# A change to a kernel

A Trainium2 kernel in raw Bass. Each change is traced through the code before it is run; then its result is given, and at the end why.

## The inputs

From the reference program:

~~~python
kernel_name = 'mk_macaron_d1_jaxref_r4_a65c74'
~~~

The reference program's inputs, by name, type and shape:

~~~text
L0_attn_x: float32 [8, 1024, 256]
L0_attn_gamma_h: float32 [256]
L0_attn_wq_h: float32 [256, 512]
L0_attn_wkv_h: float32 [256, 1024]
L0_attn_wo_h: float32 [512, 256]
L0_attn_ln_g: float32 [256]
L0_attn_ln_b: float32 [256]
L0_attn_wqkv_l: float32 [256, 1536]
L0_attn_wo_l: float32 [512, 256]
L0_attn_rt_q: float32 [256]
L0_attn_rt_kv: float32 [256]
L0_ffn_router_w: float32 [256, 8]
L0_ffn_router_b: float32 [8]
L0_ffn_W1: float32 [8, 256, 128]
L0_ffn_b1: float32 [8, 128]
L0_ffn_W2: float32 [8, 128, 256]
L0_ffn_b2: float32 [8, 256]
~~~

## The kernel

This version passes the check below. Parts that the changes do not touch are left out, as marked.

~~~python
from contextlib import ExitStack
import numpy as np
import concourse.bass as bass
from concourse import mybir
F32 = mybir.dt.float32
F32R = mybir.dt.float32r
BF16 = mybir.dt.bfloat16
U8 = mybir.dt.uint8
I32 = mybir.dt.int32
ALU = mybir.AluOpType
ACT = mybir.ActivationFunctionType
AX_X = mybir.AxisListType.X
P = 128
WIN = 64
KEYS = 4 * WIN
HALO = WIN
NSEL = 256
HEADS, DH = 8, 64
HP = HEADS // 2
# ... lines 20 to 22 left out
A_SLOTS, B_SLOTS = 8, 32
SLOTS = A_SLOTS + B_SLOTS
def build(nc, x_in, gamma_h, wq_h, wkv_h, wo_h, ln_g, ln_b, wqkv, wo_l, rt_q, rt_kv,
          router_w, router_b, w1, b1, w2, b2, out):
    pe, act, dve, pool, sp = nc.tensor, nc.scalar, nc.vector, nc.gpsimd, nc.sync
    ROWS, N, D = x_in.shape
    E, _, FF = w1.shape
    T = N // P
    C = D // P
    INNER = HEADS * DH
    HC = INNER // P
    TG = T // 2
    NG = TG * P
    ST = NSEL // P
# ... lines 37 to 43 stand in the diff
        def sem(name):
            return ctx.enter_context(nc.semaphore(name))
        base = -(-nc.sbuf_base // 64) * 64
        top = [base]
# ... lines 48 to 55 left out
        def sb(name, shape, dt=F32):
            name_of_last[0] = name
            size = int(np.prod(shape[1:])) * {BF16: 2, U8: 1}.get(dt, 4)
            return at(name, shape, dt, room(size))
        wqkv_s = [sb("wqkv_hi", [P, C, 3 * INNER], F32R), sb("wqkv_lo", [P, C, 3 * INNER], F32R)]
        wqh_s = sb("wqh", [P, C, INNER])
        wkvh_s = sb("wkvh", [P, C, 2 * INNER])
        wol_s = sb("wol", [P, HC, D])
        woh_s = sb("woh", [P, HC, D])
# ... lines 65 to 71 left out
        ident = sb("ident", [P, P])
# ... lines 73 to 76 left out
        mask = sb("mask", [P, 3, KEYS], BF16)
# ... lines 78 to 87 left out
        lrank = sb("lrank", [P, TG, E])
        l2nd = sb("l2nd", [P, TG, E])
        wt = sb("wt", [P, 2, TG])
        place_1 = sb("place_1", [P, TG, E])
# ... lines 92 to 99 stand in the diff
        xt = (at("xt_hi", [P, C, PADDED], F32R, xt_off), at("xt_lo", [P, C, PADDED], F32R, xt_off + C * PADDED * 4))
        seg = [xt_off + HALO * 4 + n * PADDED * 4 for n in range(4)]
        onehot = [[at(f"onehot{r}{h}", [P, TG, NSEL], F32R, seg[2 * r + h]) for h in range(2)] for r in range(2)]
        yr_off = room(2 * T * D * 4)
# ... lines 104 to 106 left out
        srow_off = room(2 * N * 4)
        srow = at("srow", [P, 2, N], F32, srow_off)
        z_row = at("z_row", [P, T, D], F32, srow_off)
        wst_off = x1_off
        n1, n2, n3, n4 = C * E * FF, E * D, C * 3 * INNER, C * E
        w1_st = at("w1_st", [P, C, E, FF], F32, yr_off)
        w2_st = at("w2_st", [P, E, D], F32, yr_off + n1 * 4)
        wqkv_st = at("wqkv_st", [P, C, 3 * INNER], F32, x1_off)
        rw_st = at("rw_st", [P, C, E], F32, y_off)
        b2_st = at("b2_st", [E, D], F32, y_off + 1024)
        iota_i = at("iota_i", [P, NSEL + ST], I32, y_off + 2048)
        z2 = top[0]
        qT = sb("qT", [P, HC, N])
        kT = sb("kT", [P, HC, PADDED])
# ... lines 121 to 127 stand in the diff
        rank_row = at("rank_row", [P, N], F32, hin_off)
        hq = sb("hq", [P, HC, NSEL])
        hk = sb("hk", [P, HC, NSEL])
        hv_off = room(ST * INNER * 4)
        hv = at("hv", [P, ST, INNER], F32, hv_off)
        junk = at("junk", [P, 2, N], U8, hv_off)
        sjunk = at("sjunk", [P, 2, D], U8, hv_off + 2 * N)
# ... lines 135 to 156 left out
        bank = [ctx.enter_context(nc.psum_tensor(f"bank{i}", [P, 512], F32)) for i in range(8)]
        def view(i, pattern, **kw):
            return bank[i][:, :].rearrange(pattern, **kw)
        s_const, s_small, s_late, s_wld = sem("const"), sem("small_ld"), sem("late_ld"), [sem(f"w_ld{i}") for i in range(5)]
        s_whi, s_wlo, s_wst, s_wback = sem("w_hi"), sem("w_lo"), sem("w_stored"), sem("w_back")
        s_gz = sem("gT_zero")
        s_ld = [sem(f"x_ld{i}") for i in range(3)]
        s_st = [sem(f"x_st{i}") for i in range(3)]
        s_rt, s_ex, s_gTh, s_gT = sem("route"), sem("exp2"), sem("gT_hi"), sem("gT_all")
        s_h, s_ge, s_hl, s_o, s_acc, s_ba = sem("hidden"), sem("gelu"), sem("h_lo"), sem("expert"), sem("acc"), sem("bias_acc")
        s_xhi, s_xlo = sem("xt_hi"), sem("xt_lo")
        s_bn = [sem(f"bn{i}") for i in range(3)]
        s_mv = [sem(f"mv_ready{i}") for i in range(3)]
        s_var = [sem(f"var{i}") for i in range(3)]
        s_rs = [sem(f"rs_ready{i}") for i in range(3)]
        s_rstd = [sem(f"rstd{i}") for i in range(3)]
        s_norm = [sem(f"normed{i}") for i in range(3)]
        s_full = sem("job_full")
        s_qkv, s_srow, s_rr, s_hin, s_hp = sem("qkv_left"), sem("srow_left"), sem("rank_row_left"), sem("hin"), sem("hp_left")
        s_ald = [sem(f"a_ld{i}") for i in range(2)]
        s_ast = [sem(f"a_st{i}") for i in range(2)]
# ... lines 178 to 184 stand in the diff
            own = [("gt", k, 0)] if s == 2 else [("bias", k, s - 6)] if s in (6, 7) else []
            return own + nxt
        def ffn_first(k):
            return [("T", k, 0), ("T", k, 1), ("lg", k, 0)]
        def items_of(b, a):
            if a < A_SLOTS:
                return (40 * (b - 1) + 32 + a, 10 * (b - 1) + 8 + a // HP, a % HP) if b > 0 else None
            return (40 * b + a - A_SLOTS, 10 * b + (a - A_SLOTS) // HP, (a - A_SLOTS) % HP) if b < ROWS else None
        def slots():
            for b in range(ROWS + 1):
                for a in range(SLOTS if b < ROWS else A_SLOTS):
                    yield b, a, 40 * (b - 1) + 32 + a
            for a in range(A_SLOTS, A_SLOTS + 12):
                yield ROWS, a, 40 * (ROWS - 1) + 32 + a
        def attn_jobs(b, a, j):
            jobs = []
            if a < A_SLOTS and b < ROWS:
                jobs += [("qkv", b, i) for i in range(3 * a, 3 * a + (4 if a == 7 else 3))]
            if a in (2, 3) and b > 0:
                jobs += [("rr", b - 1, a - 2)]
            s = a - A_SLOTS
            if 0 <= s < 4 and b < ROWS:
                jobs += [("srow", b, s)]
            if 6 <= s < 10 and b > 0:
                jobs += [("sc", b - 1, s - 6)]
            if b < ROWS:
                if s in (25, 26):
                    jobs += [("ga", b, s - 25)]
                if 27 <= s < 32:
# ... lines 214 to 223 stand in the diff
                return None, None
            b, i = divmod(j, 40)
            return 10 * b + i // HP, i % HP
        def heavy_tile(n):
            return n % 10 >= T
        def row_jobs0():
            return [("zt", 0, i) for i in range(4)]
        job_no = {}
        for k in range(GROUPS):
            for job in (ffn_first(0) if k == 0 else []):
                job_no[job] = len(job_no)
            for s in range(10):
                for job in ffn_jobs(k, s, GROUPS - 1):
                    job_no[job] = len(job_no)
        for job in row_jobs0():
            job_no[job] = len(job_no)
        for b_, a_, j_ in slots():
            for job in attn_jobs(b_, a_, j_):
                job_no[job] = len(job_no)
        for k in range(GROUPS, 2 * GROUPS):
            for job in (ffn_first(GROUPS) if k == GROUPS else []):
                job_no[job] = len(job_no)
# ... lines 246 to 248 left out
        def jbank(job):
            return 6 + job_no[job] % 2
        job_in_order = list(job_no)
        def left(job):
# ... lines 253 to 259 left out
            if kind == "bias":
# ... lines 261 to 269 left out
            if kind == "ga":
                return s_hin, 2 * x + i + 1
            if kind == "hp":
# ... lines 273 to 280 stand in the diff
        TILES = 10 * ROWS
        def light_before(n):
            return n // 10 * T + min(n % 10, T)
# ... lines 284 to 297 left out
        def sp_program():
# ... lines 299 to 335 left out
            for b in range(ROWS):
                sp.wait_ge(s_x2, T * (b + 1))
# ... lines 338 to 341 left out
                if b == ROWS - 2:
                    sp.wait_ge(s_pv, 40 * (ROWS - 1) + 32)
# ... lines 344 to 352 left out
            for i in range(2):
                sp.wait_ge(s_ast[i], 16 * (ROWS // 2))
# ... lines 355 to 368 left out
        def pe_program():
# ... lines 370 to 373 left out
            def claim(job):
                if job_no[job] >= 2:
                    pe.wait_ge(*left(job_in_order[job_no[job] - 2]))
                return jbank(job)
            def ffn_turn(k, pr):
                pe.wait_ge(s_norm[0], 2 * k + pr + 1)
                tb = claim(("T", k, pr))
# ... lines 381 to 384 left out
                ins.then_inc(s_full)
            def ffn_logits(k):
                pe.wait_ge(s_xlo, 2 * k + 2)
                tb = claim(("lg", k, 0))
# ... lines 389 to 395 left out
                ins.then_inc(s_full)
            def ffn_gates(k):
                pe.wait_ge(s_rt, NR * (k + 1))
                tb = claim(("gt", k, 0))
                for j in range(TG):
                    ins = pe.transpose(bank[tb][0:E, j * P:(j + 1) * P], gate[:, k % 2, j, :], ident[:, :])
                ins.then_inc(s_full)
            def ffn_bias(k, pr):
                pe.wait_ge(s_gT, k + 1)
                tb = claim(("bias", k, pr))
                for j in range(2):
                    ins = pe.matmul(bank[tb][:, j * D:(j + 1) * D], gT[:, 2 * pr + j, :], b2_s[:, :], start=True, stop=True)
                ins.then_inc(s_full)
            def ffn_group(k, last):
                cols = HALO + (k % 2) * NG
                for s in range(10):
# ... lines 412 to 421 left out
                    if s >= 2:
                        i = E * k + s - 2
                        pe.wait_ge(s_hl, i + 1)
                        for pr in range(2):
                            ob = 2 + 2 * (i % 2) + pr
# ... lines 427 to 442 left out
            def z_turn(b, i):
                pe.wait_ge(s_norm[2], 4 * b + i + 1)
                tb = claim(("zt", b, i))
# ... lines 446 to 449 left out
                ins.then_inc(s_full)
            def project(b, i):
# ... lines 452 to 455 left out
                tb = claim(("qkv", b, i))
                for c in range(C):
                    if i < 16:
                        g, kind, ch = i // 8, i // 4 % 2, i % 4
# ... lines 460 to 466 left out
                ins.then_inc(s_full)
            def score_rows(b, i):
                r, h = i // 2, i % 2
                pe.wait_ge(s_dot, 2 * T * (b + 1))
                tb = claim(("srow", b, i))
                for j in range(4):
                    ins = pe.transpose(bank[tb][:, j * P:(j + 1) * P], scol[:, r, 4 * h + j:4 * h + j + 1].broadcast_to([P, P]), ident[:, :])
                ins.then_inc(s_full)
            def rank_rows(b, h):
                pe.wait_ge(s_rk, NRK * (b + 1))
                tb = claim(("rr", b, h))
                for j in range(4):
                    ins = pe.transpose(bank[tb][:, j * P:(j + 1) * P], rank[:, 0, 4 * h + j:4 * h + j + 1].broadcast_to([P, P]), ident[:, :])
                ins.then_inc(s_full)
            def gather(b, r):
                pe.wait_ge(s_oh, 2 * b + r + 1)
                pe.wait_ge(s_ylo, T * (b + 1))
                tb = claim(("ga", b, r))
# ... lines 485 to 489 left out
                ins.then_inc(s_full)
            def heavy_project(b, i):
# ... lines 492 to 495 left out
                tb = claim(("hp", b, i))
                if i < 4:
                    w = wqh_s if r == 0 else wkvh_s
                    for j in range(2):
                        ch = 2 * (i % 2) + j
                        for c in range(C):
                            ins = pe.matmul(bank[tb][:, j * NSEL:(j + 1) * NSEL], w[:, c, ch * P:(ch + 1) * P], hin[r][:, c, :],
                                            start=(c == 0), stop=(c == C - 1))
                else:
                    for c in range(C):
                        ins = pe.matmul(bank[tb][:, :], hin[1][:, c, (i - 4) * P:(i - 3) * P], wkvh_s[:, c, INNER:2 * INNER],
                                        start=(c == 0), stop=(c == C - 1))
                ins.then_inc(s_full)
            def scatter(b, pr):
                pe.wait_ge(s_rh, 4 * b + pr + 1)
                pe.wait_ge(s_hol, ST * (b + 1))
                tb = claim(("sc", b, pr))
                for j in range(2):
                    for kk in range(ST):
                        for n in range(2):
# ... lines 516 to 523 stand in the diff
                if t < T:
                    if t == 0 and hp == 0:
                        pe.wait_ge(*left(("qkv", b, 24)))
                        pe.wait_ge(*left(("qkv", b, 23)))
                        if b == 0:
                            pe.wait_ge(s_halo, 2)
# ... lines 530 to 575 stand in the diff
                pe.wait_ge(s_oT, n + 1)
                tb = claim(("op", n, 0))
                w = woh_s if heavy_tile(n) else wol_s
                for ch in range(HC):
                    ins = pe.matmul(bank[tb][:, 0:D], oT_s[:, ch, :], w[:, ch, :], start=(ch == 0), stop=(ch == HC - 1))
                ins.then_inc(s_full)
            def job(kind, x, i):
                if kind == "qkv":
                    project(x, i)
                elif kind == "srow":
                    score_rows(x, i)
                elif kind == "rr":
                    rank_rows(x, i)
                elif kind == "ga":
                    gather(x, i)
                elif kind == "hp":
                    heavy_project(x, i)
                elif kind == "sc":
# ... lines 594 to 601 stand in the diff
            pe.wait_ge(s_wlo, 1)
            for pr in range(2):
                ffn_turn(0, pr)
            ffn_logits(0)
            pe.wait_ge(s_wlo, 6)
            for k in range(GROUPS):
                ffn_group(k, GROUPS - 1)
            for i in range(4):
                z_turn(0, i)
            for b, a, j in slots():
# ... lines 612 to 627 stand in the diff
                ffn_turn(GROUPS, pr)
            ffn_logits(GROUPS)
            pe.wait_ge(s_wback, 16 * 5)
            for k in range(GROUPS, 2 * GROUPS):
                ffn_group(k, 2 * GROUPS - 1)
        def act_program():
            def split(dst, src, ld, zero=False):
                act.wait_ge(*ld)
                act.activation(dst, src, ACT.Copy).then_inc(s_whi)
            def ffn_norm(k):
                act.wait_ge(s_rstd[0], k + 1)
                act.wait_ge(s_ld[k % 3], 16 * (k // 3 + 1))
                for q in range(TG):
                    if q % 2 == 0 and k != 0 and k != GROUPS:
                        act.wait_ge(s_full, job_no["T", k - 1, q // 2] + 1)
                    ins = act.activation(y_t[:, q, :], xb[k % 3][:, q, :], ACT.Identity, bias=stat[0]["nm"][:, q:q + 1], scale=stat[0]["rs"][:, q:q + 1])
                    if q % 2:
                        ins.then_inc(s_norm[0])
            def ffn_hi(k, pr):
                job = ("T", k, pr)
                act.wait_ge(s_full, job_no[job] + 1)
# ... lines 649 to 651 left out
                act.activation(xt[0][:, :, col:col + 2 * P], view(jbank(job), "p (c n) -> p c n", c=C), ACT.Copy).then_inc(s_xhi)
            def ffn_gates(k):
                job = ("gt", k, 0)
                act.wait_ge(s_full, job_no[job] + 1)
                if k % GROUPS > 0:
                    act.wait_ge(s_full, job_no["bias", k - 1, 1] + 1)
                gp = view(jbank(job), "p (t n) -> p t n", t=TG)[0:E]
                act.activation(gT[0:E, :, :], gp, ACT.Copy)
                act.activation(gT[64:64 + E, :, :], gp, ACT.Copy).then_inc(s_gTh)
            def ffn_gelu(i):
# ... lines 662 to 665 left out
                act.activation(hh[i % NH][:, :], bank[i % 2][:, :], ACT.Gelu, bias=b1_s[:, i % E:i % E + 1]).then_inc(s_ge)
# ... lines 667 to 677 left out
            def attn_y(p):
# ... lines 679 to 684 left out
                for q in range(TG):
                    ins = act.activation(y_row[:, g * TG + q, :], x1[b % 2][:, g * TG + q, :], ACT.Identity,
                                         bias=stat[1]["nm"][:, q:q + 1], scale=stat[1]["rs"][:, q:q + 1])
                ins.then_inc(s_norm[1])
            def attn_z(p):
# ... lines 690 to 694 left out
                for q in range(TG):
                    ins = act.activation(z_row[:, g * TG + q, :], y_row[:, g * TG + q, :], ACT.Identity,
                                         bias=stat[2]["nm"][:, q:q + 1], scale=stat[2]["rs"][:, q:q + 1])
                    if q % 2:
                        ins.then_inc(s_norm[2])
            def attn_yr(b, t):
                if t == 0:
                    act.wait_ge(s_dot, 2 * T * (b + 1))
                    act.wait_ge(s_rn, 5 * 2 * (b + 1))
                    if b > 0:
                        act.wait_ge(s_full, job_no["ga", b - 1, 1] + 1)
                act.activation(yr[0][:, t, :], y_row[:, t, :], ACT.Copy, scale=rn[:, t // TG, t % TG:t % TG + 1]).then_inc(s_yhi)
            def evac(kind, x, i):
# ... lines 708 to 710 left out
                act.wait_ge(s_full, job_no[job] + 1)
                pv = bank[jbank(job)]
                if kind == "zt":
# ... lines 714 to 716 left out
                    if x > 0 and i == 0:
                        act.wait_ge(s_full, job_no["ga", x - 1, 1] + 1)
# ... lines 719 to 726 left out
                elif kind == "qkv":
# ... lines 728 to 731 left out
                    if i < 16:
                        g, kk, ch = i // 8, i // 4 % 2, i % 4
# ... lines 734 to 737 left out
                    else:
                        if i == 16 and x > 0:
                            act.wait_ge(s_pv, 40 * x - 8)
                        ins = act.activation(V[:, i - 16, :], pv[:, :], ACT.Copy)
                    ins.then_inc(s_qkv)
                elif kind == "srow":
                    if x > 0 and i == 0:
                        act.wait_ge(s_full, job_no["zt", x, 3] + 1)
                    act.activation(srow[:, i // 2, (i % 2) * 512:(i % 2 + 1) * 512], pv[:, :], ACT.Copy).then_inc(s_srow)
                elif kind == "rr":
                    if i == 0:
                        act.wait_ge(s_full, job_no["hp", x, 5] + 1)
                    act.activation(rank_row[:, i * 512:(i + 1) * 512], pv[:, :], ACT.Copy).then_inc(s_rr)
                elif kind == "ga":
                    if i == 0 and x > 0:
                        act.wait_ge(s_rh, 4 * x)
                    for c in range(C):
                        ins = act.activation(hin[i][:, c, :], pv[:, c * NSEL:(c + 1) * NSEL], ACT.Copy, scale=gam_s[:, c:c + 1])
                    ins.then_inc(s_hin)
                elif kind == "hp":
                    if i < 4:
                        dst = hq if i < 2 else hk
                        act.activation(dst[:, 2 * (i % 2):2 * (i % 2) + 2, :], view(jbank(job), "p (j n) -> p j n", j=2), ACT.Copy,
                                       scale=DH ** -0.5 if i < 2 else 1.0).then_inc(s_hp)
                    else:
# ... lines 763 to 773 stand in the diff
                        act.wait_ge(s_full, job_no["sc", x // 10 - 1, 3] + 1)
# ... lines 775 to 797 stand in the diff
            act.dma_start(gam_s[:, :], gamma_h.rearrange("(c p) -> p c", p=P), allow_slow_non_contiguous=True).then_inc(s_small, 16)
            act.dma_start(lng_s[:, :], ln_g.rearrange("(c p) -> p c", p=P), allow_slow_non_contiguous=True).then_inc(s_small, 16)
            act.dma_start(lnb_s[:, :], ln_b.rearrange("(c p) -> p c", p=P), allow_slow_non_contiguous=True).then_inc(s_small, 16)
            act.dma_start(rt_s[:, 0, :], rt_q.rearrange("(a n) -> a n", a=1).broadcast_to([P, D]), allow_slow_non_contiguous=True).then_inc(s_small, 16)
            act.dma_start(rt_s[:, 1, :], rt_kv.rearrange("(a n) -> a n", a=1).broadcast_to([P, D]), allow_slow_non_contiguous=True).then_inc(s_small, 16)
# ... lines 803 to 810 left out
            for at_ in (0, 32):
                act.activation(b2_s[at_:at_ + E, :], b2_st[:, :], ACT.Copy).then_inc(s_whi)
# ... lines 813 to 821 left out
            for i in range(4):
                evac("zt", 0, i)
            for b, a, j in slots():
# ... lines 825 to 838 stand in the diff
                if b + 1 < ROWS and s in (15, 17):
                    attn_y(2 * (b + 1) + (s - 15) // 2)
                if b + 1 < ROWS and s in (25, 27):
# ... lines 842 to 847 left out
        def dve_program():
            def stats(i, n, tiles):
                if n > 0:
                    dve.wait_ge(s_mv[i], n)
                for j, tile in enumerate(tiles):
# ... lines 853 to 872 left out
            def ffn_route(k):
# ... lines 874 to 876 left out
                dve.wait_ge(s_full, job_no[job] + 1)
                dve.tensor_tensor(lg[:, :, :], lgp[:, :, 0, :], rb_s[:, :].unsqueeze(1).broadcast_to([P, TG, E]), ALU.add).then_inc(s_rt)
                dve.wait_ge(s_rt, n + 1)
                dve.tensor_tensor(lg[:, :, :], lgp[:, :, 1, :], lg[:, :, :], ALU.add).then_inc(s_rt)
                dve.wait_ge(s_rt, n + 2)
                dve.tensor_reduce(lmax[:, :], lg[:, :, :], AX_X, ALU.max).then_inc(s_rt)
# ... lines 883 to 887 left out
                dve.tensor_tensor(cmp_e[:, :, :, :], cmp_e[:, :, :, :], lower_e[:, :, :].unsqueeze(1).broadcast_to([P, TG, E, E]), ALU.mult).then_inc(s_rt)
                dve.wait_ge(s_rt, n + 6)
                dve.tensor_tensor(cmp_g[:, :, :, :], cmp_g[:, :, :, :], cmp_e[:, :, :, :], ALU.add).then_inc(s_rt)
                dve.wait_ge(s_rt, n + 7)
                dve.tensor_reduce(lrank[:, :, :], cmp_g[:, :, :, :], AX_X, ALU.add).then_inc(s_rt)
                dve.wait_ge(s_rt, n + 8)
                dve.scalar_tensor_tensor(out=l2nd[:, :, :], in0=lrank[:, :, :], scalar=1.0, in1=lg[:, :, :], op0=ALU.is_equal, op1=ALU.mult).then_inc(s_rt)
                dve.wait_ge(s_rt, n + 9)
                dve.tensor_reduce(t2nd[:, :], l2nd[:, :, :], AX_X, ALU.add).then_inc(s_rt)
                dve.wait_ge(s_rt, n + 10)
                dve.tensor_tensor(t2nd[:, :], t2nd[:, :], lmax[:, :], ALU.subtract).then_inc(s_rt)
            def ffn_gate(k):
                n = NR * k
                dve.wait_ge(s_ex, k + 1)
                dve.tensor_scalar(wt[:, 0, :], t2nd[:, :], 1.0, 2.0, ALU.add, ALU.mult).then_inc(s_rt)
                dve.wait_ge(s_rt, n + 12)
                dve.reciprocal(wt[:, 0, :], wt[:, 0, :]).then_inc(s_rt)
                dve.wait_ge(s_rt, n + 13)
                dve.tensor_tensor(wt[:, 1, :], t2nd[:, :], wt[:, 0, :], ALU.mult).then_inc(s_rt)
                dve.wait_ge(s_rt, n + 14)
                w_of = [wt[:, i, :].unsqueeze(2).broadcast_to([P, TG, E]) for i in range(2)]
                dve.scalar_tensor_tensor(out=place_1[:, :, :], in0=lrank[:, :, :], scalar=1.0, in1=w_of[1], op0=ALU.is_equal, op1=ALU.mult).then_inc(s_rt)
                g = gate[:, k % 2, :, :]
                dve.scalar_tensor_tensor(out=g, in0=lrank[:, :, :], scalar=0.0, in1=w_of[0], op0=ALU.is_equal, op1=ALU.mult).then_inc(s_rt)
                dve.wait_ge(s_rt, n + 16)
                dve.tensor_tensor(g, g, place_1[:, :, :], ALU.add).then_inc(s_rt)
# ... lines 914 to 918 left out
            def ffn_acc(k, e):
# ... lines 920 to 922 left out
                for t in range(TG):
# ... lines 924 to 930 left out
                    ob = 2 + 2 * (i % 2) + t // 2
                    dve.scalar_tensor_tensor(out=x, in0=bank[ob][:, (t % 2) * D:(t % 2 + 1) * D], scalar=gate[:, k % 2, t, e:e + 1], in1=x,
                                             op0=ALU.mult, op1=ALU.add).then_inc(s_acc)
            def ffn_bias(k, pr):
                job = ("bias", k, pr)
                dve.wait_ge(s_full, job_no[job] + 1)
                dve.wait_ge(s_acc, 4 * (E * k + 4 + pr) + 2 * pr + 2)
                here = xb[k % 3][:, 2 * pr:2 * pr + 2, :]
                dve.tensor_tensor(here, view(jbank(job), "p (t n) -> p t n", t=2), here, ALU.add).then_inc(s_ba)
# ... lines 940 to 957 left out
            def split(dst, src, hi, n):
                dve.wait_ge(s_whi, n)
                dve.tensor_tensor(dst, src, hi.bitcast(F32), ALU.subtract).then_inc(s_wlo)
# ... lines 961 to 968 left out
            def dots(b, t):
                dve.wait_ge(s_norm[1], 2 * b + t // TG + 1)
                if t == 0 and b > 0:
                    dve.wait_ge(s_full, job_no["srow", b - 1, 3] + 1)
                    dve.wait_ge(s_rk, NRK * b)
                if t == 0:
                    dve.wait_ge(s_xll, 4 * b + 4)
                    if b > 1:
                        dve.wait_ge(s_full, job_no["sc", b - 2, 3] + 1)
                for r in range(2):
# ... lines 979 to 981 left out
                    dve.tensor_tensor_reduce(scj[:, :], y_row[:, t, :], rt_s[:, r, :], 1.0, 0.0, ALU.mult, ALU.add, scol[:, r, t:t + 1]).then_inc(s_dot)
            def yr_lo(b, t):
                dve.wait_ge(s_yhi, T * b + t + 1)
                dve.scalar_tensor_tensor(out=yr[1][:, t, :], in0=y_row[:, t, :], scalar=rn[:, t // TG, t % TG:t % TG + 1],
                                         in1=yr[0][:, t, :].bitcast(F32), op0=ALU.mult, op1=ALU.subtract).then_inc(s_ylo)
            def rank_piece(b, i):
                r, t, half = i // 16, i % 16 // 2, i % 2
                n = NRK * b
                if i == 0:
                    for q in (2, 3):
                        dve.wait_ge(*left(("srow", b, q)))
                    if b > 0:
                        dve.wait_ge(s_rk, n)
                        dve.wait_ge(s_pv, 40 * b)
                        dve.wait_ge(s_full, job_no["rr", b - 1, 1] + 1)
# ... lines 997 to 1002 left out
                if half == 0:
# ... lines 1004 to 1007 left out
                    if t > 0:
                        dve.tensor_scalar(jk[:, 0:t * P], srow[:, r, 0:t * P], s, 0.0, ALU.is_gt, ALU.add, accum_out=k4[:, 0:1]).then_inc(s_rk)
                    if t < T - 1:
                        dve.tensor_scalar(jk[:, (t + 1) * P:N], srow[:, r, (t + 1) * P:N], s, 0.0, ALU.is_ge, ALU.add, accum_out=k4[:, 1:2]).then_inc(s_rk)
                else:
                    dve.scalar_tensor_tensor(out=sj[:, 0:P], in0=srow[:, r, d], scalar=s, in1=later[:, :],
                                             op0=ALU.is_ge, op1=ALU.mult, accum_out=k4[:, 2:3]).then_inc(s_rk)
                    dve.scalar_tensor_tensor(out=sj[:, P:2 * P], in0=srow[:, r, d], scalar=s, in1=not_later[:, :],
                                             op0=ALU.is_gt, op1=ALU.mult, accum_out=k4[:, 3:4]).then_inc(s_rk)
                    if t == T - 1:
                        dve.wait_ge(s_rk, rank_count(b, r, t, 1))
                        dve.tensor_reduce(rank[:, r, :], rank4[:, r, :, :], AX_X, ALU.add).then_inc(s_rk)
            def one_hots(b, r):
                dve.wait_ge(s_rk, rank_count(b, r, T - 1, 1) + 1)
                dve.wait_ge(s_full, job_no["qkv", b, 24] + 1)
# ... lines 1023 to 1025 left out
            def rank_hots(b, pr):
                dve.wait_ge(*left(("rr", b, 1)))
                dve.wait_ge(*left(("rr", b, 0)))
                if pr >= 2:
                    dve.wait_ge(s_full, job_no["sc", b, pr - 2] + 1)
                elif b > 0:
                    dve.wait_ge(s_full, job_no["sc", b - 1, pr + 2] + 1)
                if b + 1 < ROWS:
                    dve.wait_ge(s_xll, 4 * (b + 1) + pr % 2 + 3)
                    dve.wait_ge(s_dot, 2 * T * (b + 2))
                for kk in range(ST):
                    ins = dve.tensor_scalar(rank_hot[pr % 2][:, kk, :], rank_row[:, pr * 2 * P:(pr + 1) * 2 * P], iota_col[:, kk:kk + 1], None, ALU.is_equal)
# ... lines 1038 to 1069 stand in the diff
                if kind == "sc":
                    dve.wait_ge(s_full, job_no[job] + 1)
                    dve.wait_ge(s_x2, T * (x + 1))
                    here = x1[x % 2][:, 2 * i:2 * i + 2, :]
                    dve.tensor_tensor(here, view(jbank(job), "p (t n) -> p t n", t=2), here, ALU.add).then_inc(s_sca)
                elif kind == "op" and not heavy_tile(x):
                    b, t = divmod(x, 10)
                    dve.wait_ge(s_full, job_no[job] + 1)
                    dve.tensor_tensor(x1[b % 2][:, t, :], pv[:, 0:D], x1[b % 2][:, t, :], ALU.add).then_inc(s_x2)
                elif kind == "op":
                    b, t = divmod(x, 10)
                    dve.wait_ge(s_hhi, ST * b + t - T + 1)
                    dve.tensor_tensor(ho[1][:, t - T, :], pv[:, 0:D], ho[0][:, t - T, :].bitcast(F32), ALU.subtract).then_inc(s_hol)
# ... lines 1083 to 1102 left out
            for b, a, j in slots():
                s = a - A_SLOTS
                if 0 <= j < 40 * ROWS:
                    maxima(b, a)
                if b < ROWS and s < 0:
# ... lines 1108 to 1116 stand in the diff
                    for i in rank_pieces(s):
                        rank_piece(b, i)
                    if 5 <= s < 13:
# ... lines 1120 to 1122 left out
                if b + 1 < ROWS:
# ... lines 1124 to 1134 left out
        def pool_program():
            def rstd(i, n, after):
                t = stat[i]
                pool.wait_ge(s_mv[i], n + 1)
                if n > 0:
                    pool.wait_ge(s_norm[i], after)
                    pool.wait_ge(s_rstd[i], n)
                pool.tensor_scalar(t["vt"][:, :], t["mv"][:, :, 1], LN_EPS, None, ALU.add).then_inc(s_var[i])
                pool.tensor_scalar(t["nm"][:, :], t["mv"][:, :, 0], -1.0, None, ALU.mult).then_inc(s_var[i])
                pool.wait_ge(s_var[i], 2 * n + 1)
                pool.tensor_tensor(t["rs"][:, :], t["vt"][:, :], minus_half[:, :], ALU.pow).then_inc(s_rs[i])
                pool.wait_ge(s_rs[i], n + 1)
                pool.wait_ge(s_var[i], 2 * n + 2)
                pool.tensor_tensor(t["nm"][:, :], t["nm"][:, :], t["rs"][:, :], ALU.mult).then_inc(s_rstd[i])
            def row_norm(p):
                b, g = divmod(p, 2)
                n, mv = rn[:, g, :], stat[2]["mv"]
                pool.wait_ge(s_mv[2], p + 1)
                if b > 0:
                    pool.wait_ge(s_yhi, T * b)
                    pool.wait_ge(s_ylo, T * b)
                pool.tensor_tensor(n, mv[:, :, 0], mv[:, :, 0], ALU.mult).then_inc(s_rn)
                pool.wait_ge(s_rn, 5 * p + 1)
                pool.tensor_tensor(n, n, mv[:, :, 1], ALU.add).then_inc(s_rn)
                pool.wait_ge(s_rn, 5 * p + 2)
                pool.tensor_scalar(n, n, float(D), NORM_MIN ** 2, ALU.mult, ALU.max).then_inc(s_rn)
                pool.wait_ge(s_rn, 5 * p + 3)
                pool.tensor_tensor(n, n, minus_half[:, :], ALU.pow).then_inc(s_rn)
                pool.wait_ge(s_rn, 5 * p + 4)
                pool.tensor_scalar(n, n, float(D) ** 0.5, None, ALU.mult).then_inc(s_rn)
# ... lines 1165 to 1167 left out
            def ffn_group(k, last):
                for s in range(10):
                    if s == 0 and k < last:
                        rstd(0, k + 1, 2 * k + 2)
# ... lines 1172 to 1175 left out
                    if s == 9 and k < last:
                        exp2nd(k + 1)
            def xl_lo(b, i):
                job = ("zt", b, i)
# ... lines 1180 to 1188 stand in the diff
            pool.memset(ident[:], 0.0).then_inc(s_const)
            pool.memset(later[:], 0.0).then_inc(s_const)
            pool.memset(not_later[:], 1.0).then_inc(s_const)
            pool.memset(lower_e[:], 1.0).then_inc(s_const)
            pool.memset(minus_half, -0.5).then_inc(s_const)
            pool.memset(euler, float(np.e)).then_inc(s_const)
            pool.memset(mask[:], 0.0).then_inc(s_const)
            for part in xt:
                pool.memset(part[:, :, 0:HALO].bitcast(F32), 0.0)
                pool.memset(part[:, :, HALO + N:PADDED].bitcast(F32), 0.0)
# ... lines 1199 to 1203 left out
            pool.affine_select(out=ident[:, :], in_=ident[:, :], compare_op=ALU.not_equal, fill=1.0, base=0, pattern=[[-1, P]], channel_multiplier=1).then_inc(s_const)
# ... lines 1205 to 1208 left out
            pool.memset(mask[0:WIN, :, 3 * WIN:KEYS], MASKED).then_inc(s_const)
            pool.wait_ge(s_const, 18)
            pool.memset(mask[0:WIN, 0, 0:WIN], MASKED).then_inc(s_const)
            pool.wait_ge(s_const, 19)
            pool.memset(mask[WIN:P, :, 0:WIN], MASKED).then_inc(s_const)
            pool.wait_ge(s_const, 20)
            pool.memset(mask[WIN:P, 2, 3 * WIN:KEYS], MASKED).then_inc(s_const)
            pool.wait_ge(s_const, CONST)
            rstd(0, 0, 0)
            exp2nd(0)
            for k in range(GROUPS):
                ffn_group(k, GROUPS - 1)
                if k in (12, 13):
                    rstd(1, k - 12, k - 12)
                if k in (14, 15):
                    rstd(2, k - 14, 2 * (k - 14))
                    row_norm(k - 14)
            for i in range(4):
                xl_lo(0, i)
            pool.wait_ge(s_o, 2 * E * GROUPS)
            pool.wait_ge(s_full, job_no["bias", GROUPS - 1, 1] + 1)
            for i in range(3):
                pool.wait_ge(s_st[i], 16 * ((GROUPS - 1 - i) // 3 + 1))
# ... lines 1232 to 1245 stand in the diff
            exp2nd(GROUPS)
            for k in range(GROUPS, 2 * GROUPS):
                ffn_group(k, 2 * GROUPS - 1)
        pe_program()
# ... lines 1250 to 1271 left out
~~~

## The check

Each version is built for the chip and then run in the instruction-level simulator with its race detector on. The run must end, and the outputs must be finite and agree with the reference within bounds. A version can fail by a data race, a semaphore race, a deadlock, NaN or inf, wrong values, a read of memory that it has not written, or a refusal by the build. The simulator fills memory that was never written with NaN and refuses most reads of bytes that still belong to an earlier tile. The race detector takes semaphore waits and drains, with what follows from them, as order. Queue order serves between TensorE's matmuls and transposes, except in the row-tile case below; on another engine it does not order a compute instruction's write after an earlier compute instruction's read, whatever the distance. It also counts as data races, when nothing orders them, two engines on one PSUM bank and 32-partition quadrant, reads included; two matmuls from different row tiles of one tiling mode into one bank and quadrant; and two Pool instructions in which different Q7 cores both read or both write the same 16 partitions, the cores being counted from each operand's start partition. A wait on an engine's compute instruction covers its earlier compute instructions. Most reads of SBUF or PSUM bytes last written under another tensor's name are refused, padding included.

## Change 1, to the kernel above

~~~diff
--- before.py
+++ after.py
@@ -37,7 +37,8 @@
     PADDED = N + 2 * HALO
     GROUPS = 2 * ROWS
     NH = 3
-    NP = 3
+    NP = 4
+    NS = 3
     assert FF == P and KEYS == NSEL and HC == 4 and TG == 4 and C == 2
     ctx = ExitStack()
     with ctx:
@@ -92,8 +93,8 @@
         t2nd = sb("t2nd", [P, TG])
         gate = sb("gate", [P, 2, TG, E])
         nmax = sb("nmax", [P, 4, 2])
-        den = sb("den", [P, 2, HEADS])
-        rden = sb("rden", [P, HEADS])
+        den = sb("den", [P, 4, 2])
+        rden = sb("rden", [P, 4, 2])
         x1_off = room(2 * T * D * 4)
         x1 = [at(f"x1_{i}", [P, T, D], F32, x1_off + i * T * D * 4) for i in range(2)]
         xt_off = room(2 * C * PADDED * 4)
@@ -121,7 +122,6 @@
         V = sb("V", [P, T + 1, INNER])
         prob = [sb(f"prob{i}", [P, 2, KEYS]) for i in range(NP)]
         probT = [sb(f"probT{i}", [P, 4, P]) for i in range(2)]
-        o_s = sb("o_s", [P, INNER])
         oT_s = sb("oT_s", [P, HC, P])
         hin_off = room(2 * C * NSEL * 4)
         hin = [at(f"hin{r}", [P, C, NSEL], F32, hin_off + r * C * NSEL * 4) for r in range(2)]
@@ -178,7 +178,7 @@
         s_rn, s_xlf, s_xll, s_halo = sem("rn_step"), sem("xl_f"), sem("xl_lo"), sem("halo")
         s_dot, s_yhi, s_ylo = sem("dot"), sem("yr_hi"), sem("yr_lo")
         s_sim, s_nm, s_soft, s_tp, s_pt, s_pv = sem("sim"), sem("nmax_ready"), sem("soft"), sem("probT_p"), sem("probT_s"), sem("pv")
-        s_rden, s_on, s_oT, s_x2, s_hhi, s_hol = sem("rden_ready"), sem("o_normed"), sem("oT_ready"), sem("x2"), sem("ho_hi_ready"), sem("ho_lo_ready")
+        s_rden, s_pn, s_oT, s_x2, s_hhi, s_hol = sem("rden_ready"), sem("prob_normed"), sem("oT_ready"), sem("x2"), sem("ho_hi_ready"), sem("ho_lo_ready")
         s_rk, s_oh, s_rh, s_sca = sem("rank_step"), sem("onehot_ready"), sem("rank_hot_ready"), sem("scatter_add")
         def ffn_jobs(k, s, last):
             nxt = [] if k == last else [("T", k + 1, 0)] if s == 3 else [("T", k + 1, 1)] if s == 4 else [("lg", k + 1, 0)] if s == 8 else []
@@ -214,10 +214,9 @@
                     if s > 27 and b + 1 < ROWS:
                         jobs += [("zt", b + 1, s - 28)]
                     jobs += [("hp", b, i) for i in ((0,), (1,), (2, 3), (4,), (5,))[s - 27]]
-            for back, kind in ((4, "ot"), (5, "op")):
-                n, hp = tile_at(j - back)
-                if n is not None and hp == HP - 1:
-                    jobs += [(kind, n, 0)]
+            n, hp = tile_at(j - 6)
+            if n is not None and hp == HP - 1:
+                jobs += [("op", n, 0)]
             return jobs
         def tile_at(j):
             if not 0 <= j < 40 * ROWS:
@@ -273,8 +272,6 @@
                 return s_hp, 6 * x + i + 1
             if kind == "sc":
                 return s_sca, 4 * x + i + 1
-            if kind == "ot":
-                return s_oT, x + 1
             return (s_hol, ST * (x // 10) + x % 10 - T + 1) if heavy_tile(x) else (s_x2, light_before(x + 1))
         NR = 17
         NRK = 1 + 2 * (4 * T - 2) + 2
@@ -516,8 +513,6 @@
                             ins = pe.matmul(bank[tb][:, j * D:(j + 1) * D], rank_hot[pr % 2][:, kk, j * P:(j + 1) * P], ho[n][:, kk, :],
                                             start=(kk == 0 and n == 0), stop=(kk == ST - 1 and n == 1))
                 ins.then_inc(s_full)
-            def head(hp, h):
-                return hp // 2 * 4 + hp % 2 + 2 * h
             def scores(b, a):
                 j, n, hp = items_of(b, a)
                 t = n % 10
@@ -530,46 +525,40 @@
                 elif t == T and hp == 0:
                     for i in (4, 5):
                         pe.wait_ge(*left(("hp", b - 1, i)))
-                if j >= 2:
-                    if heavy_tile(tile_at(j - 2)[0]):
-                        pe.wait_ge(s_soft, j - 1)
+                for h in range(2):
+                    g = 2 * j + h
+                    if g >= NS:
+                        if heavy_tile(tile_at((g - NS) // 2)[0]):
+                            pe.wait_ge(s_soft, g - NS + 1)
+                        else:
+                            pe.wait_ge(s_nm, g - NS + 1)
+                    hs = slice(h * DH, (h + 1) * DH)
+                    if t < T:
+                        ins = pe.matmul(bank[g % NS][:, 0:KEYS], qT[hs, hp, t * P:(t + 1) * P], kT[hs, hp, t * P:t * P + KEYS], start=True, stop=True)
                     else:
-                        pe.wait_ge(s_nm, j - 1)
-                sv = view(j % 2, "p (h k) -> p h k", h=2)
-                for h in range(2):
-                    hs, ch = slice(hp % 2 * DH, (hp % 2 + 1) * DH), head(hp, h) // 2
-                    if t < T:
-                        ins = pe.matmul(sv[:, h, :], qT[hs, ch, t * P:(t + 1) * P], kT[hs, ch, t * P:t * P + KEYS], start=True, stop=True)
-                    else:
-                        ins = pe.matmul(sv[:, h, :], hq[hs, ch, (t - T) * P:(t - T + 1) * P], hk[hs, ch, :], start=True, stop=True)
-                ins.then_inc(s_sim)
+                        ins = pe.matmul(bank[g % NS][:, 0:KEYS], hq[hs, hp, (t - T) * P:(t - T + 1) * P], hk[hs, hp, :], start=True, stop=True)
+                    ins.then_inc(s_sim)
             def turn(j):
-                pe.wait_ge(s_soft, j + 1)
+                pe.wait_ge(s_pn, j + 1)
                 if j >= 2:
                     pe.wait_ge(s_pt, j - 1)
                 for h in range(2):
                     for kk in range(2):
-                        ins = pe.transpose(bank[2 + j % 2][:, (2 * h + kk) * P:(2 * h + kk + 1) * P], prob[j % NP][:, h, kk * P:(kk + 1) * P], ident[:, :])
+                        ins = pe.transpose(bank[3 + j % 2][:, (2 * h + kk) * P:(2 * h + kk + 1) * P], prob[j % NP][:, h, kk * P:(kk + 1) * P], ident[:, :])
                 ins.then_inc(s_tp)
             def values(j):
                 n, hp = tile_at(j)
-                t, ob = n % 10, 4 + n % 2
+                t = n % 10
                 pe.wait_ge(s_pt, j + 1)
-                if hp == 0 and n >= 2:
-                    pe.wait_ge(s_on, n - 1)
-                for h in range(2):
-                    hd = head(hp, h)
-                    hs = slice(hd * DH, (hd + 1) * DH)
-                    for kk in range(2):
-                        ins = pe.matmul(bank[ob][:, hs], probT[j % 2][:, 2 * h + kk, :], V[:, t + kk, hs] if t < T else hv[:, kk, hs],
-                                        start=(kk == 0), stop=(kk == 1))
+                if hp == 0 and n >= 1:
+                    pe.wait_ge(s_oT, n)
+                for kk in range(2):
+                    for h in range(2):
+                        hd = 2 * hp + h
+                        hs = slice(hd * DH, (hd + 1) * DH)
+                        ins = pe.matmul(bank[5][h * DH:(h + 1) * DH, hp * P:(hp + 1) * P], V[:, t + kk, hs] if t < T else hv[:, kk, hs],
+                                        probT[j % 2][:, 2 * h + kk, :], start=(kk == 0), stop=(kk == 1))
                 ins.then_inc(s_pv)
-            def out_turn(n):
-                pe.wait_ge(s_on, n + 1)
-                tb = claim(("ot", n, 0))
-                for ch in range(HC):
-                    ins = pe.transpose(bank[tb][:, ch * P:(ch + 1) * P], o_s[:, ch * P:(ch + 1) * P], ident[:, :])
-                ins.then_inc(s_full)
             def out_proj(n):
                 if n == 0:
                     pe.wait_ge(s_late, 64)
@@ -594,8 +583,6 @@
                     scatter(x, i)
                 elif kind == "zt":
                     z_turn(x, i)
-                elif kind == "ot":
-                    out_turn(x)
                 else:
                     out_proj(x)
             pe.wait_ge(s_const, CONST)
@@ -612,16 +599,16 @@
                 todo = attn_jobs(b, a, j)
                 for n, what in enumerate(todo[0:1]):
                     job(*what)
-                if 0 <= j - 2 < 40 * ROWS:
-                    turn(j - 2)
+                if 0 <= j - 3 < 40 * ROWS:
+                    turn(j - 3)
                 for n, what in enumerate(todo[1:2]):
                     job(*what)
                 if 0 <= j < 40 * ROWS:
                     scores(b, a)
                 for n, what in enumerate(todo[2:3]):
                     job(*what)
-                if 0 <= j - 3 < 40 * ROWS:
-                    values(j - 3)
+                if 0 <= j - 4 < 40 * ROWS:
+                    values(j - 4)
                 for n, what in enumerate(todo[3:]):
                     job(*what)
             for pr in range(2):
@@ -763,11 +750,6 @@
                         if i == 4:
                             act.wait_ge(s_rk, NRK * (x + 1))
                         act.activation(hv[:, i - 4, :], pv[:, :], ACT.Copy).then_inc(s_hp)
-                elif kind == "ot":
-                    if x >= 1:
-                        act.wait_ge(s_full, job_no["op", x - 1, 0] + 1)
-                    ins = act.activation(oT_s[:, :, :], view(jbank(job), "p (c n) -> p c n", c=HC), ACT.Copy)
-                    ins.then_inc(s_oT)
                 else:
                     n = x % 10 - T
                     if n == 0 and x >= 10:
@@ -775,23 +757,27 @@
                     act.activation(ho[0][:, n, :], pv[:, 0:D], ACT.Copy).then_inc(s_hhi)
             def exps(b, a):
                 j, n, hp = items_of(b, a)
-                act.wait_ge(s_nm, j + 1)
-                if j >= NP:
+                if j >= 4:
+                    act.wait_ge(s_rden, j - 3)
+                light = n % 10 < T
+                if not light:
                     act.wait_ge(s_tp, j - NP + 1)
-                if hp == 0 and n >= 2:
-                    act.wait_ge(s_on, n - 1)
-                light = n % 10 < T
-                src = prob[j % NP] if light else view(j % 2, "p (h k) -> p h k", h=2)
                 for h in range(2):
-                    hd = hp // 2 * 4 + hp % 2 + 2 * h
-                    ins = act.activation(prob[j % NP][:, h, :], src[:, h, :], ACT.Exp, bias=nmax[:, j % 4, h:h + 1], scale=-1.0 if light else 1.0,
-                                         accum_out=den[:, n % 2, hd:hd + 1])
-                ins.then_inc(s_soft)
+                    g = 2 * j + h
+                    act.wait_ge(s_nm, g + 1)
+                    src = prob[j % NP][:, h, :] if light else bank[g % NS][:, 0:KEYS]
+                    act.activation(prob[j % NP][:, h, :], src, ACT.Exp, bias=nmax[:, j % 4, h:h + 1], scale=-1.0 if light else 1.0,
+                                   accum_out=den[:, j % 4, h:h + 1]).then_inc(s_soft)
             def turned(j):
                 act.wait_ge(s_tp, j + 1)
                 if j >= 2:
                     act.wait_ge(s_pv, j - 1)
-                act.activation(probT[j % 2][:, :, :], view(2 + j % 2, "p (a n) -> p a n", a=4), ACT.Copy).then_inc(s_pt)
+                act.activation(probT[j % 2][:, :, :], view(3 + j % 2, "p (a n) -> p a n", a=4), ACT.Copy).then_inc(s_pt)
+            def values_left(n):
+                act.wait_ge(s_pv, 40 * (n // 10) + 4 * (n % 10) + HP)
+                if n >= 1:
+                    act.wait_ge(s_full, job_no["op", n - 1, 0] + 1)
+                act.activation(oT_s[:, :, :], view(5, "p (c n) -> p c n", c=HC), ACT.Copy).then_inc(s_oT)
             act.dma_start(rb_s[:, :], router_b.rearrange("(a n) -> a n", a=1).broadcast_to([P, E]), allow_slow_non_contiguous=True).then_inc(s_small, 16)
             act.dma_start(b1_s[:, :], b1.rearrange("e f -> f e"), allow_slow_non_contiguous=True).then_inc(s_small, 16)
             act.dma_start(b2_st[:, :], b2).then_inc(s_small, 16)
@@ -825,14 +811,17 @@
                 todo = attn_jobs(b, a, j)
                 for what in todo[0:1]:
                     evac(*what)
-                if 0 <= j - 2 < 40 * ROWS:
-                    turned(j - 2)
+                if 0 <= j - 3 < 40 * ROWS:
+                    turned(j - 3)
                 for what in todo[1:2]:
                     evac(*what)
                 if 0 <= j < 40 * ROWS:
                     exps(b, a)
                 for what in todo[2:]:
                     evac(*what)
+                n, hp = tile_at(j - 4)
+                if n is not None and hp == HP - 1:
+                    values_left(n)
                 s = a - A_SLOTS
                 if b < ROWS and 4 <= s < 12:
                     attn_yr(b, s - 4)
@@ -1038,32 +1027,25 @@
                 ins.then_inc(s_rh)
             def maxima(b, a):
                 j, n, hp = items_of(b, a)
-                dve.wait_ge(s_sim, j + 1)
+                t = n % 10
                 if j >= 4:
-                    dve.wait_ge(s_soft, j - 3)
-                sv = view(j % 2, "p (h k) -> p h k", h=2)
-                t = n % 10
-                if t < T:
-                    if j >= NP:
-                        dve.wait_ge(s_tp, j - NP + 1)
-                    which = 0 if t == 0 else 2 if t == T - 1 else 1
-                    for h in range(2):
-                        ins = dve.tensor_tensor_reduce(prob[j % NP][:, h, :], sv[:, h, :], mask[:, which, :], -1.0, 3e38, ALU.add, ALU.min, nmax[:, j % 4, h:h + 1])
-                else:
-                    ins = dve.tensor_reduce(nmax[:, j % 4, :], sv, AX_X, ALU.max, negate=True)
-                ins.then_inc(s_nm)
-            def o_norm(n):
-                j = n // 10 * 40 + n % 10 * HP + HP - 1
-                dve.wait_ge(s_soft, j + 1)
-                if n > 0:
-                    dve.wait_ge(s_on, n)
-                dve.reciprocal(rden[:, :], den[:, n % 2, :]).then_inc(s_rden)
-                dve.wait_ge(s_pv, j + 1)
-                dve.wait_ge(s_rden, n + 1)
-                if n > 0:
-                    dve.wait_ge(s_full, job_no["ot", n - 1, 0] + 1)
-                dve.tensor_tensor(o_s[:, :].rearrange("p (h d) -> p h d", h=HEADS), view(4 + n % 2, "p (h d) -> p h d", h=HEADS),
-                                  rden[:, :].unsqueeze(2).broadcast_to([P, HEADS, DH]), ALU.mult).then_inc(s_on)
+                    dve.wait_ge(s_soft, 2 * (j - 3))
+                if t < T and j >= NP:
+                    dve.wait_ge(s_tp, j - NP + 1)
+                which = 0 if t == 0 else 2 if t == T - 1 else 1
+                for h in range(2):
+                    g = 2 * j + h
+                    dve.wait_ge(s_sim, g + 1)
+                    if t < T:
+                        ins = dve.tensor_tensor_reduce(prob[j % NP][:, h, :], bank[g % NS][:, 0:KEYS], mask[:, which, :], -1.0, 3e38, ALU.add, ALU.min, nmax[:, j % 4, h:h + 1])
+                    else:
+                        ins = dve.tensor_reduce(nmax[:, j % 4, h:h + 1], bank[g % NS][:, 0:KEYS], AX_X, ALU.max, negate=True)
+                    ins.then_inc(s_nm)
+            def reciprocals(j):
+                dve.wait_ge(s_soft, 2 * (j + 1))
+                if j >= 4:
+                    dve.wait_ge(s_pn, j - 3)
+                dve.reciprocal(rden[:, j % 4, :], den[:, j % 4, :]).then_inc(s_rden)
             def evac(kind, x, i):
                 job = (kind, x, i)
                 pv = bank[jbank(job)]
@@ -1108,9 +1090,8 @@
                     dots(b, a)
                 for what in attn_jobs(b, a, j):
                     evac(*what)
-                n, hp = tile_at(j - 3)
-                if n is not None and hp == HP - 1:
-                    o_norm(n)
+                if 0 <= j - 1 < 40 * ROWS:
+                    reciprocals(j - 1)
                 if b > 0 and 5 <= s < 9:
                     rank_hots(b - 1, s - 5)
                 if b < ROWS:
@@ -1180,9 +1161,9 @@
                 pool.wait_ge(*left(job))
                 col = HALO + i * 2 * P
                 pool.tensor_tensor(xt[1][:, :, col:col + 2 * P], xf_t[i % 2][:, :, :], xt[0][:, :, col:col + 2 * P].bitcast(F32), ALU.subtract).then_inc(s_xll)
-            def zero_halo(first):
-                for n, side in enumerate((slice(0, HALO), slice(HALO + N, PADDED))):
-                    pool.memset(kT[:, :, side], 0.0).then_inc(s_halo)
+            def prob_norm(j):
+                pool.wait_ge(s_rden, j + 1)
+                pool.tensor_tensor(prob[j % NP][:, :, :], prob[j % NP][:, :, :], rden[:, j % 4, :].unsqueeze(2).broadcast_to([P, 2, KEYS]), ALU.mult).then_inc(s_pn)
             n = 0
             pool.memset(gT[:].bitcast(F32), 0.0).then_inc(s_const)
             pool.memset(b2_s[:].bitcast(F32), 0.0).then_inc(s_const)
@@ -1232,14 +1213,19 @@
             pool.wait_ge(s_wst, 16 * 5)
             pool.memset(kT[:, :, 0:HALO], 0.0).then_inc(s_halo)
             pool.memset(kT[:, :, HALO + N:PADDED], 0.0).then_inc(s_halo)
-            for b in range(1, ROWS):
-                rstd(1, 2 * b, 2 * b)
-                rstd(1, 2 * b + 1, 2 * b + 1)
-                for p in (2 * b, 2 * b + 1):
-                    rstd(2, p, 2 * p)
-                    row_norm(p)
-                for i in range(4):
-                    xl_lo(b, i)
+            for b, a, j in slots():
+                s = a - A_SLOTS
+                if 0 <= j - 1 < 40 * ROWS:
+                    prob_norm(j - 1)
+                if b + 1 < ROWS:
+                    if s in (14, 16):
+                        rstd(1, 2 * (b + 1) + (s - 14) // 2, 2 * (b + 1) + (s - 14) // 2)
+                    if s in (20, 22):
+                        p = 2 * (b + 1) + (s - 20) // 2
+                        rstd(2, p, 2 * p)
+                        row_norm(p)
+                    if 28 <= s < 32:
+                        xl_lo(b + 1, s - 28)
             pool.wait_ge(s_pv, 40 * (ROWS - 1) + 32)
             pool.memset(gT[:].bitcast(F32), 0.0).then_inc(s_gz)
             rstd(0, GROUPS, 2 * GROUPS)
~~~

### Trace

1. The hunks, in order.
- `NP = 4` and `NS = 3`: four `prob` buffers, three score banks.
- `den` and `rden` become `[P, 4, 2]`, indexed by item modulo 4.
- `o_s` goes.
- `s_on` gives way to `s_pn`.
- `attn_jobs`: the "ot" job goes and "op" moves to `tile_at(j - 6)`; `left` loses "ot".
- `scores`: one bank `g % NS` per head, `g = 2*j + h`; `s_sim` rises twice per item.
- `turn`: banks 3 and 4, waits `s_pn`. `values`: transposed output in bank 5. `out_turn` goes.
- PE slots: `turn(j - 3)`, `values(j - 4)`.
- ACT: `exps` per head, `turned` on banks 3 and 4, new `values_left` writes `oT_s`.
- DVE: `maxima` per head, `reciprocals(j - 1)` replaces `o_norm`.
- Pool: `zero_halo` goes, `prob_norm` arrives, and the row loop becomes a slot loop holding `rstd`, `row_norm` and `xl_lo`.

2. Space. The fourth `prob` costs 2*256*4 = 2048 bytes per partition and `o_s` gives back 512*4 = 2048. `den` goes from 64 to 32 bytes and `rden` stays at 32. There is no growth.

3. Score banks. Does bank `g % 3` receive two row tiles unordered? Items g and g+3 differ in parity, so the row tile does alternate between partitions 0 and 64. The write of g waits `s_nm >= g-2` (light) or `s_soft >= g-2` (heavy), and that reader waited `s_sim` of g-3 itself (DVE, light) or through DVE's `s_nm` (ACT, heavy). The two matmuls are therefore ordered by semaphores, as are the DVE and ACT reads of the bank. A heavy bank is read by ACT only after `act.wait_ge(s_nm, g + 1)`, so DVE and ACT do not meet there.

4. First use of bank 2 by scores (j=1, g=2) has no bank wait. Can it meet the FFN's last DVE reads? Item 0 has already waited `s_halo` 2, and Pool raises that only after waiting on `s_st[i]` for every group's store. A store carries the finished `xb`; its own wait on SP is left out, so only that last link is unseen.

5. Values in bank 5. Head h writes partitions 64h to 64h+63 with contraction over 128 rows, so this is one row tile with two column positions. `kk` is the outer loop, so two accumulation groups are open together. The Trainium skill's PSUM page says start flags clear a bank per 32-partition quadrant, and the heads occupy different quadrants, hence neither clears the other. Head pairs use disjoint columns and finish one after another. Reuse for the next tile waits `s_oT >= n`, which `values_left(n-1)` raises.

6. Reuse of the small buffers.
- `prob[j % 4]` at item 4: DVE waits `s_tp >= 1`; heavy ACT waits the same count. `turn` itself follows `s_pn`, so Pool has finished too.
- `nmax[:, j % 4]`: `s_soft >= 2*(j-3)`, both heads of item j-4.
- `den`: ACT waits `s_rden >= j-3`. `rden`: DVE waits `s_pn >= j-3`.
Each is a full ring of four.

7. Output projection. `op(n)` runs at slot J+6, where J is the tile's last item. `values(J)` and `values_left(n)` are at J+4, and `values_left(n)` waits `op(n-1)`, issued at J+2. The order is forward.

8. Pool operand check: `prob` and `rden` are SBUF, and the op is an in-place multiply within each core's own partitions. It is legal.

9. Pool's queue is new in kind: `prob_norm` now sits behind blocking norm work. Can a wait in `rstd` depend on something needing a later `prob_norm`? Per slot Pool does `prob_norm(j - 1)` and then, at s in (14, 16), `rstd(1, ...)`. At b=0 that is n=2 with `s_norm[1] >= 2` and n=3 with `s_norm[1] >= 3`. ACT does `attn_y(2)` at the end of s=15, before Pool's s=16 demand matters; Pool has issued `prob_norm(15)` by then. ACT slot 15 needs `turned(12)`, which needs only `prob_norm(12)`. This pair closes.

10. Next pair, s in (20, 22), b=0: at s=20, p=2, `rstd(2, 2, 4)` waits `s_norm[2] >= 4`. `attn_z` increments when `q % 2`, twice per call with TG=4. The two calls for row 0 give 4, so that wait is met.

11. At s=22, p=3, `rstd(2, 3, 6)` waits `pool.wait_ge(s_norm[i], after)` with `after` = 6. The third `attn_z`, p=2, must complete first. Where is it on ACT? The slot loop prints `attn_y` under `s in (15, 17)` and then `if b + 1 < ROWS and s in (25, 27):`, whose body line is left out. `attn_z` is the call that fits: two norm halves two slots apart, ahead of the "zt" jobs at s 28 to 31 that wait `s_norm[2]`. It is placed after `turned` and `exps` in its slot.

12. Follow the engines with Pool parked at s=22.
- Pool has issued `prob_norm(21)` before `rstd`, so `s_pn` ends at 22. `prob_norm(22)` belongs to slot 23, behind the blocked wait.
- PE slot 24: `turn(21)` waits `s_pn >= 22`, met. Slot 25: `turn(22)` waits `s_pn >= 23`, never met.
- ACT slot 25: `turned(j - 3)` = `turned(22)` waits `s_tp >= 23`, which only `turn(22)` supplies.
- `attn_z(2)` lies later in that same ACT slot, so `s_norm[2]` stays at 4.
The cycle is Pool `rstd(2,3,6)` → ACT `attn_z(2)` → ACT `turned(22)` → PE `turn(22)` → Pool `prob_norm(22)` → `rstd(2,3,6)`. Every queue runs in program order, so no timing avoids it.

13. Could `attn_z(2)` come earlier on ACT? `z_row` shares bytes with `srow` (`srow_off`), which row 0's rank pieces read through the middle slots, so a late placement is natural. The printed part of the slot loop up to `attn_y` contains no `attn_z`, and the omitted lines follow the (25, 27) test. Even an `attn_z` at the end of slot 25 is one slot too late. The old Pool loop had no `prob_norm` in it, so waiting there was harmless.

14. The remaining waits, `xl_lo(b+1, ...)` at s 28 to 31, lie beyond the stall.

15. Weighing. The bank and buffer rings close. The stall in step 12 comes in row 0's slots, on every schedule, and rests on one unprinted call whose place the printed condition fixes closely. The forecast is a deadlock at b=0, around slot 25.

Verdict before the run: it deadlocks (chance of passing: 7 in 100).

### Result

The version deadlocked.

~~~text
DeadlockException: Deadlock detected!
simulate(): machine quiescent with 10 timeline(s) still parked — deadlock:
  Core 0: PE waits for PL, PL waits for ACT, ACT waits for PE.
  Core 0: PE is stuck at I-4312 (EventSemaphore, just before kernel.py:547): prob_normed (Sem173) is 22 and must be >= 23. PL I-31382 (TensorTensor, kernel.py:1166) would add 1, but comes 12 instructions after I-31361, where PL is stuck; 297 more instructions would add to it.
  Core 0: PL is stuck at I-31361 (EventSemaphore, just before kernel.py:1123): normed2 (Sem148) is 4 and must be >= 6. ACT I-16833 (Activation, kernel.py:683) would add 1, but comes 7 instructions after I-16822, where ACT is stuck; 27 more instructions would add to it.
  Core 0: ACT is stuck at I-16822 (EventSemaphore, just before kernel.py:775): probT_p (Sem169) is 22 and must be >= 23. PE I-4316 (Matmult, kernel.py:547) would add 1, but comes 4 instructions after I-4312, where PE is stuck; 297 more instructions would add to it.
  Core 0: SP is stuck at I-32968 (EventSemaphore, just before kernel.py:336): x2 (Sem175) is 4 and must be >= 8. DVE I-24041 (TensorTensor, kernel.py:1060) would add 1, but comes 4 instructions after I-24037, where DVE is s
~~~

## Trying a fix

Step 12 found this: `prob_normed` 22 below 23 stops PE in `turn(22)`, `normed2` 4 below 6 stops PL in `rstd(2, 3, 6)`, and `probT_p` 22 below 23 stops ACT in `turned(22)`. Pool must reach that `rstd` after `prob_norm(22)`. SP's line is cut; its `x2` wait follows.

~~~diff
--- before.py
+++ after.py
@@ -1221,6 +1221,6 @@
                     if s in (14, 16):
                         rstd(1, 2 * (b + 1) + (s - 14) // 2, 2 * (b + 1) + (s - 14) // 2)
-                    if s in (20, 22):
-                        p = 2 * (b + 1) + (s - 20) // 2
+                    if s in (20, 26):
+                        p = 2 * (b + 1) + (s - 20) // 6
                         rstd(2, p, 2 * p)
                         row_norm(p)
~~~

At s=26 Pool has issued `prob_norm(25)`, so ACT can finish slot 25, where `attn_z(2)` likely stands. The next `attn_z`, likely at s=27, finds the new statistics, and `xl_lo` still starts at 28. The first `rstd` of the pair and those at 14 and 16 wait for nothing in a later ACT slot. No space or count changes. The risk is a fault in slots the stall hid, or a left-out wait counting `s_sim` or `s_soft` once per item. Chance of passing: 77 in 100.

The patched version passed the check.

The run bears out the cause: with the later `rstd` moved behind `prob_norm(25)`, the cycle is gone, and the simulator's check passes; the patched version was not run on a chip. The patch cures the fault and keeps the whole change. It shortens the lead of each odd p's statistics over its `attn_z`, whose exact slot is inferred from a left-out line. By the printed order s=24 would likely serve too.

## Why change 1 failed

The rule comes from the code: a queue parked on a wait runs nothing behind it, so what another engine needs before it can end that wait has to be issued ahead of the wait. Before the change the Pool loop held only the norm calls and `xl_lo`, and `turn` waited for ACT's `s_soft`, not for Pool. A chip would hang too; the Trainium skill's debugging page names unsatisfiable semaphore waits as a cause of hangs (not run).

The trace in hindsight. The forecast was right, by the real cause. Step 12 decided it, and it holds against the code and the message. Steps 11 to 13 rested on a left-out line, the place of `attn_z` after `s in (25, 27)`. The message settles that ACT's next increment of normed2 lies behind the stuck `s_tp` wait; the patched version, which only delays the odd p to s=26, agrees. The link left unseen in step 4, that a store follows the last DVE reads, raised no complaint in the patched version. No second fault was named, and none showed.

To carry over. When per-item work joins a queue that already holds blocking waits, find for each wait the slot in which its increment is issued, and check that the incrementing engine can reach that slot with only the items issued ahead of the wait.
